# A change to a kernel

A Trainium2 kernel in raw Bass. Each change is traced through the code before it is run; then its result is given, and at the end why.

## The kernel

This version passes the check below. Parts that the changes do not touch are left out, as marked.

~~~python
from contextlib import ExitStack
import concourse.bass as bass
from concourse import mybir
ALU = mybir.AluOpType
ACT = mybir.ActivationFunctionType
AX = mybir.AxisListType
F32 = mybir.dt.float32
BF16 = mybir.dt.bfloat16
I32 = mybir.dt.int32
P = 128
DEBUG = False
def build(nc, t_in, out, dbg=None):
    N, D = t_in["x"].shape
    E = t_in["src"].shape[0]
    HID = t_in["wqkvs"].shape[1]
    LS, LT = t_in["wlr"].shape[0], t_in["wqkvs"].shape[0]
    FF = t_in["w1t"].shape[2]
    HEADS = 8
    DH = HID // HEADS
    VW = DH + 1
    KV = HID + HEADS * VW
    FC = FF // P
    T = -(-N // P)
    NP = T * P
    LAST = N - (T - 1) * P
    DUMMY = NP
    CH = 8
    CH_LOG = 3
    NB = 4
    GMAX = T + E // CH + NB
    EJ = -(-E // P)
    EL = E - (P - 1) * EJ
    JB = next(j for j in range(32, 0, -1) if EJ % (2 * j) == 0)
    DEG_CLAMP = 4095.0
    NEG = -1.0e30
    ZW = 512
    Z_STORES = 16 * (3 + -(-((E + CH) // ZW) // P))
    G = next(g for g in (5, 4, 3, 2, 1) if T % g == 0)
    SS = 64
    SC = SS // CH
    LO = 32
    HI = NP // LO
    PAIRS = -(-T // 2)
    Q = 32
    W_LOADS = 16 * (2 + LT + 2 + 1 + 6 + 2)
    ctx = ExitStack()
    with ctx:
        def sb(name, shape, dt=F32):
            return ctx.enter_context(nc.sbuf_tensor(name, shape, dt))
        def ps(name):
            return ctx.enter_context(nc.psum_tensor(name, [P, 512], F32))
        def sem(name):
            return ctx.enter_context(nc.semaphore(name))
        def dram(name, shape, dt=F32):
            return nc.dram_tensor(name, shape, dt, kind="Internal").ap()
        src_run = dram("src_run", (2 * E + CH,), I32)
        natural = dram("natural", (3, 64 * 64))
        posrec = dram("posrec", (NP, 4), I32)
        slot_ids = dram("slot_ids", (GMAX + NB, P, CH), I32)
        xtab = dram("xtab", (NP + 1, D))
        kvtab = dram("kvtab", (NP + 1, KV))
        counts = dram("counts", (2 * PAIRS, HI, P * LO), BF16)
        diff_i = sb("diff_i", [P, P], I32)
        ident = sb("ident", [P, P])
        upper = sb("upper", [P, P])
        iota64_i = sb("iota64_i", [P, P], I32)
        iota64 = sb("iota64", [P, P], BF16)
        iota8 = sb("iota8", [P, CH])
        node_i = sb("node_i", [P, T], I32)
        nodekey_i = sb("nodekey_i", [64, 64], I32)
        nodekey = sb("nodekey", [64, 64])
        zeros = sb("zeros", [P, ZW])
        posn = sb("posn", [P, T, 4], I32)
        deg_pos = sb("deg_pos", [P, T])
        off_pos = sb("off_pos", [P, T])
        inv_cnt = sb("inv_cnt", [P, T])
        chunks_f = sb("chunks_f", [32, 4])
        chunks_i = sb("chunks_i", [32, 4], I32)
        meta = sb("meta", [1, 32], I32)
        meta_f = sb("meta_f", [1, 4])
        meta_i = sb("meta_i", [1, 4], I32)
        pool_a = sb("pool_a", [P, NB * CH * KV])
        pool_b = sb("pool_b", [P, T * KV])
        dst_i = pool_b[:, 0:EJ].bitcast(I32)
        dhi_i = pool_b[:, EJ:2 * EJ].bitcast(I32)
        dhi = pool_b[:, 2 * EJ:3 * EJ]
        dlo = pool_b[:, 3 * EJ:4 * EJ]
        hot_hi = [pool_a[:, JB * 32 * u:JB * 32 * (u + 1)].bitcast(BF16).rearrange("p (j c) -> p j c", c=64) for u in range(2)]
        hot_lo = [pool_a[:, JB * 32 * (2 + u):JB * 32 * (3 + u)].bitcast(BF16).rearrange("p (j c) -> p j c", c=64) for u in range(2)]
        keys_bc = pool_a[:, 0:NP]
        greater = pool_a[:, NP:2 * NP]
        deg_nat = sb("deg_nat", [64, 64])
        off_nat = sb("off_nat", [64, 64])
        key_nat = sb("key_nat", [64, 64])
        rowsum = sb("rowsum", [64, 2])
        nat_row = sb("nat_row", [T, 3, P])
        nat_col = sb("nat_col", [P, 3, T])
        rank_f = sb("rank_f", [P, T])
        rank_i = sb("rank_i", [P, T], I32)
        rec = sb("rec", [P, T, 4], I32)
        run_at = sb("run_at", [P, 1])
        run_i = sb("run_i", [P, NB, 1], I32)
        raw = sb("raw", [P, NB, CH], I32)
        left = sb("left", [P, 1])
        valid = sb("valid", [P, CH])
# ... lines 106 to 165 left out
        NC = G
        free_a = arena[:, :, :, :].rearrange("p a t d -> p (a t d)")
        def half(base, at, n):
            return base[:, at:at + n // 2].bitcast(BF16)
        cw = P * LO // 2
# ... lines 171 to 190 left out
        SL = (T * SS + (NB - 1) * CH)
        slot_list = pool_b[:, T * D:T * D + SL].bitcast(I32)
        cq = half(pool_b, T * D + SL, 4 * Q * LO)[0:HI, :].rearrange("a (v c f) -> a v c f", v=2, c=2)
        psum = [ps(f"psum{i}") for i in range(8)]
        p_hist, p_t, p_y = psum[0:3]
        p_big = psum[4:6]
        p_turn = psum[0:2]
        p_wide = psum[2:4]
        p_f2 = psum[4:6]
        p_acc = psum[6]
        p_t2 = psum[7]
        names = """const_pool const_dve dst_free dst_ld src_ld zero_st hot_ready hot_used hist_done
            pre_ready pre_done nat_ready nat_st nat_ld nat_ldb nat_turned rec_ready rec_st pos_ld deg_ready degT_done
            cnt_ready base_done meta_ready run_ready raw_in ids_ready ids_stored xgath
            x_ready x_st w_ld w_free catp catt catc mm_done y_free
            out_ready out_st past_wait ones_ready b1_done b1_used w1_ld kv_ready kv_st d_ready e_done z_ready z_done var_ready std_done h1_ready h1_turned h1T_ready f1_done g_done f2_done hs_ready hs_turned hT_ready proj_done x1_ready x1_turned xT_ready hi_done hi_ready gelu_done fvar_ready fstd_done h_saved w_ready sum_done acc_saved o_done
            raw64_ld lists_ready lists_st halves_ready halves_turned halvesT_ready halvesT_saved hot2_ready hot2_used
            cq_used cq_ready cq_got counts_st xnat_ld x3_ready big_done dbg_s""".split()
        S = {n: sem(n) for n in names}
        raw_ld = [sem(f"raw_ld{u}") for u in range(NB)]
        ids_st = [sem(f"ids_st{u}") for u in range(NB)]
        SG, TR = [([sem(f"{w}_ids_ld{u}") for u in range(NB)], [sem(f"{w}_rows_ld{u}") for u in range(NB)],
                   sem(f"{w}_chunk_done"), sem(f"{w}_gathered")) for w in ("sage", "tran")]
        cq_st = [sem(f"cq_st{v}") for v in range(2)]
        cnt_ld = [sem(f"cnt_ld{i}") for i in range(NC)]
        def base(eng, t):
            return eng.value_load(meta[0:1, bass.ds(t, 1)], min_val=0, max_val=GMAX)
        def chunk_total(eng):
            return eng.value_load(meta[0:1, T:T + 1], min_val=NB, max_val=GMAX)
        def wait_count(eng, semaphore, count):
            eng.wait_ge(semaphore, count)
            eng.sem_inc(S["past_wait"], 1)
        block = ctx.enter_context(nc.Block())
        @block.sync
        def _(sp):
            sp.dma_start(src_run[0:E].rearrange("(a b) -> a b", a=625),
                         t_in["src"].rearrange("(a b) -> a b", a=625)).then_inc(S["src_ld"], 16)
            sp.dma_start(xtab[0:N, :], t_in["x"]).then_inc(S["src_ld"], 16)
            sp.wait_ge(S["dst_free"], 1)
            sp.dma_start(dst_i[0:P - 1, :], t_in["dst"][0:(P - 1) * EJ].rearrange("(p j) -> p j", j=EJ)).then_inc(S["dst_ld"], 16)
            sp.dma_start(dst_i[P - 1:P, 0:EL], t_in["dst"][(P - 1) * EJ:E].rearrange("(p j) -> p j", p=1)).then_inc(S["dst_ld"], 16)
            sp.wait_ge(S["const_dve"], 1)
            zi = zeros[:, :].bitcast(I32)
            n_tail = E + CH
            rows = n_tail // ZW
            for r in range(0, rows, P):
                m = min(P, rows - r)
                sp.dma_start(src_run[E + r * ZW:E + (r + m) * ZW].rearrange("(p j) -> p j", j=ZW), zi[0:m, :]).then_inc(S["zero_st"], 16)
            sp.dma_start(src_run[E + rows * ZW:2 * E + CH].rearrange("(p j) -> p j", p=1), zi[0:1, 0:n_tail - rows * ZW]).then_inc(S["zero_st"], 16)
            sp.dma_start(xtab[N:NP + 1, :], zeros[0:NP + 1 - N, 0:D]).then_inc(S["zero_st"], 16)
            sp.dma_start(kvtab[DUMMY:DUMMY + 1, :], zeros[0:1, 0:KV]).then_inc(S["zero_st"], 16)
            for tile, name in ((wlr, "wlr"), (wqkvs, "wqkvs")):
                sp.dma_start(tile[:, :, :], t_in[name].rearrange("l k n -> k l n")).then_inc(S["w_ld"], 16)
            for layer in range(LT):
                sp.dma_start(w2[:, layer, :, :], t_in["w2t"][layer].rearrange("(c k) n -> k c n", k=P)).then_inc(S["w_ld"], 16)
            for tile, name in ((wi, "wi"), (wo, "wo")):
                sp.dma_start(tile[:, :], t_in[name]).then_inc(S["w_ld"], 16)
            sp.dma_start(b1_row[:, :], t_in["b1"].rearrange("l (c k) -> (l c) k", k=P)).then_inc(S["w_ld"], 16)
            for tile, name in ((bl_bc, "bl"), (wbeta_bc, "wbeta"), (lng_bc, "lng"), (lnb_bc, "lnb")):
                flat = t_in[name].rearrange("(a l) n -> a (l n)", a=1)
                sp.dma_start(tile[:, :, :].rearrange("p l n -> p (l n)"), flat.partition_broadcast(P)).then_inc(S["w_ld"], 16)
            for tile, name in ((bqkvs_row, "bqkvs"), (b2_row, "b2")):
                sp.dma_start(tile[:, :, :], t_in[name].rearrange("(a l) n -> a l n", a=1)).then_inc(S["w_ld"], 16)
            for tile, name in ((bi_bc, "bi"), (bo_bc, "bo")):
                sp.dma_start(tile[:, :], t_in[name].partition_broadcast(P)).then_inc(S["w_ld"], 16)
            sp.wait_ge(S["nat_ready"], 1)
            for i, t in enumerate((key_nat, off_nat, deg_nat)):
# ... lines 258 to 289 left out
            def lists_by_chunk():
                with sp.Fori(0, total, NB) as g:
                    k = g // NB
                    for u in range(NB):
                        wait_count(sp, raw_ld[u], 16 * k + 16)
                        sp.sem_inc(S["raw_in"], 1)
                        wait_count(sp, S["ids_ready"], g + (u + 1))
                        sp.dma_start(slot_ids[bass.ds(g + u, 1), :, :].rearrange("a p s -> (a p) s"), ids_out[:, u, :]).then_inc(ids_st[u], 16)
                    for u in range(NB):
                        wait_count(sp, ids_st[u], 16 * k + 16)
                    sp.sem_inc(S["ids_stored"], NB)
            def lists_and_counts():
                sp.wait_ge(S["lists_ready"], 1)
                with sp.Fori(0, T) as t:
                    lo = base(sp, t)
                    with sp.Fori(lo, base(sp, t + 1)) as g:
                        at = (t * SS + (g - lo) * CH).with_bounds(min_val=0, max_val=SL - CH)
                        sp.dma_start(slot_ids[bass.ds(g, 1), :, :].rearrange("a p s -> (a p) s"), slot_list[:, bass.ds(at, CH)]).then_inc(S["lists_st"], 16)
                with sp.Fori(0, PAIRS) as k:
                    for v in range(4):
                        wait_count(sp, S["cq_ready"], 4 * k + (v + 3))
                        sp.dma_start(counts[bass.ds(2 * k, 2), :, v * Q * LO:(v + 1) * Q * LO].rearrange("c a f -> a c f"), cq[:, v % 2, :, :]).then_inc(cq_st[v % 2], 16)
                for v in range(2):
                    sp.wait_ge(cq_st[v], 16 * 2 * PAIRS)
                wait_count(sp, S["lists_st"], total * 16)
            def counts_in():
                with sp.Fori(0, LS) as layer:
                    with sp.If(layer > 0):
                        wait_count(sp, S["x_st"], layer * (16 * T))
                        wait_count(sp, S["mm_done"], layer * T)
                    sp.dma_start(xnat.rearrange("a b f -> a (b f)"), xtab[0:NP, :].rearrange("(a b) f -> a (b f)", b=LO)).then_inc(S["xnat_ld"], 16)
                    load_counts(layer)
            def load_counts(layer):
                with sp.Fori(0, T // G) as j:
                    for i in range(G):
                        n = layer * T + j * G + i
                        wait_count(sp, S["big_done"], n + 1)
                        sp.dma_start(cnt[i].rearrange("a d b -> a (d b)"), counts[bass.ds(j * G + i, 1), :, :].rearrange("c a f -> (c a) f")).then_inc(cnt_ld[i], 16)
            with sp.If(base(sp, 1) > SC):
# ... lines 329 to 334 left out
            def load_w1(layer):
                wait_count(sp, S["f1_done"], layer * T + 1)
                sp.dma_start(w1[:, :], t_in["w1t"][bass.ds(layer, 1), :, :].rearrange("a k n -> (a k) n")).then_inc(S["w1_ld"], 16)
            feed(TR, LT, load_w1)
            sp.wait_ge(S["out_st"], 16 * T)
        @block.gpsimd
        def _(pool):
            nc.gpsimd.iota(diff_i[:, :], pattern=[[1, P]], base=0, channel_multiplier=-1).then_inc(S["const_pool"], 1)
            nc.gpsimd.iota(iota64_i[:, :], pattern=[[1, P]], base=0, channel_multiplier=0).then_inc(S["const_pool"], 1)
            nc.gpsimd.iota(node_i[:, :], pattern=[[P, T]], base=0, channel_multiplier=1).then_inc(S["const_pool"], 1)
            nc.gpsimd.iota(nodekey_i[:, :], pattern=[[-1, 64]], base=4095, channel_multiplier=-64).then_inc(S["const_pool"], 1)
            pool.wait_ge(S["rec_ready"], 1)
            for t in range(T):
                pool.indirect_dma_start(posrec, bass.IndirectOffsetOnAxis(ap=rank_i[:, t:t + 1], axis=0),
                                        rec[:, t, :], None).then_inc(S["rec_st"], 16)
            pool.wait_ge(S["pos_ld"], 16)
            pool.wait_ge(S["src_ld"], 32)
            pool.wait_ge(S["zero_st"], Z_STORES)
            for t in range(T):
                pool.indirect_dma_start(x0[:, t, :], None, xtab,
                                        bass.IndirectOffsetOnAxis(ap=posn[:, t, 0:1], axis=0)).then_inc(S["xgath"], 16)
            pool.wait_ge(S["meta_ready"], 1)
            total = chunk_total(pool)
            runs = src_run.rearrange("(n a) -> n a", a=1)
            def run_by_chunk():
                with pool.Fori(0, total, NB) as g:
                    for u in range(NB):
                        wait_count(pool, S["run_ready"], g + (u + 1))
                        pool.indirect_dma_start(raw[:, u, :], None, runs,
                                                bass.IndirectOffsetOnAxis(ap=run_i[:, u, :], axis=0)).then_inc(raw_ld[u], 16)
            def gather(sems, layer, table, rows):
                ids_ld, rows_ld = sems[0:2]
                with pool.Fori(0, total, NB) as g:
                    k = (layer * total + g) // NB
                    for u in range(NB):
                        wait_count(pool, ids_ld[u], 16 * k + 16)
                        for s in range(CH):
                            pool.indirect_dma_start(rows[:, u, s, :], None, table,
                                                    bass.IndirectOffsetOnAxis(ap=ids[:, u, s:s + 1], axis=0)).then_inc(rows_ld[u], 16)
            def all_read(sems, layer):
                for u in range(NB):
                    wait_count(pool, sems[1][u], 16 * CH * ((layer + 1) * total // NB))
            def store(table, rows, ready, stored, count):
                for t in range(T):
                    wait_count(pool, ready, count * T + (t + 1))
                    pool.indirect_dma_start(table, bass.IndirectOffsetOnAxis(ap=posn[:, t, 0:1], axis=0),
                                            rows[:, t, :], None).then_inc(stored, 16)
                wait_count(pool, stored, count * (16 * T) + 16 * T)
            with pool.If(base(pool, 1) > SC):
                run_by_chunk()
                with pool.Fori(0, LS - 1) as layer:
                    gather(SG, layer, xtab, xs)
                    all_read(SG, layer)
                    store(xtab, xp, S["x_ready"], S["x_st"], layer)
                gather(SG, LS - 1, xtab, xs)
            with pool.Else():
                for t in range(T):
                    pool.indirect_dma_start(raw64[:, t, :], None, runs,
                                            bass.IndirectOffsetOnAxis(ap=posn[:, t, 1:2], axis=0)).then_inc(S["raw64_ld"], 16)
                with pool.Fori(0, LS - 1) as layer:
                    wait_count(pool, S["xnat_ld"], 16 * layer + 16)
                    store(xtab, xp, S["x_ready"], S["x_st"], layer)
            pool.wait_ge(S["x_ready"], LS * T)
            store(kvtab, kvn, S["kv_ready"], S["kv_st"], 0)
            with pool.Fori(0, LT - 1) as layer:
                gather(TR, layer, kvtab, kv)
                all_read(TR, layer)
                store(kvtab, kvn, S["kv_ready"], S["kv_st"], layer + 1)
            gather(TR, LT - 1, kvtab, kv)
            for t in range(T):
                pool.wait_ge(S["out_ready"], t // G + 1)
                m = P if t < T - 1 else LAST
                pool.indirect_dma_start(out, bass.IndirectOffsetOnAxis(ap=posn[0:m, t, 0:1], axis=0),
                                        y_all[0:m, t, :], None).then_inc(S["out_st"], 16)
        @block.vector
        def _(dve):
            nc.vector.memset(dst_i, -1).then_inc(S["dst_free"], 1)
            nc.vector.memset(zeros[:, :], 0.0).then_inc(S["const_dve"], 1)
            nc.vector.memset(floors[:, 0:LS - 1], 0.0)
            nc.vector.memset(floors[:, LS - 1:LS], -3.0e38)
            dve.wait_ge(S["const_pool"], 4)
            nc.vector.tensor_scalar(ident[:, :], diff_i[:, :], 0.0, None, ALU.is_equal)
            nc.vector.tensor_scalar(upper[:, :], diff_i[:, :], 0.0, None, ALU.is_gt)
            nc.vector.tensor_copy(iota64[:, :], iota64_i[:, :])
            nc.vector.tensor_copy(iota8[:, :], iota64_i[:, 0:CH])
            nc.vector.tensor_copy(nodekey[:, :], nodekey_i[:, :])
            dve.wait_ge(S["dst_ld"], 32)
            nc.vector.tensor_scalar(dhi_i, dst_i, 6, None, ALU.arith_shift_right)
            dve.drain()
            nc.vector.tensor_copy(dhi, dhi_i)
            nc.vector.tensor_scalar(dst_i, dst_i, 63, None, ALU.bitwise_and)
            dve.drain()
            nc.vector.tensor_copy(dlo, dst_i)
            dve.drain().then_inc(S["const_dve"], 1)
            with dve.Fori(0, EJ // (2 * JB)) as i:
                for u in range(2):
                    wait_count(dve, S["hot_used"], 2 * i + (u + 1))
                    grid = iota64[:, 0:64].unsqueeze(1).to_broadcast((P, JB, 64))
                    for hot, half in ((hot_hi, dhi), (hot_lo, dlo)):
                        ins = nc.vector.tensor_tensor(
                            hot[u], grid,
# ... lines 436 to 439 left out
            nc.vector.tensor_copy(deg_nat[:, :], p_hist[0:64, 0:64])
            nc.vector.tensor_reduce(rowsum[:, 0:1], p_hist[0:64, 0:64], AX.X, ALU.add).then_inc(S["pre_ready"], 1)
            dve.drain()
            nc.vector.tensor_scalar(key_nat[:, :], deg_nat[:, :], DEG_CLAMP, 4096.0, ALU.min, ALU.mult)
# ... lines 444 to 449 left out
            dve.drain()
            nc.vector.tensor_tensor(off_nat[:, :], off_nat[:, :], deg_nat[:, :], ALU.subtract).then_inc(S["nat_ready"], 1)
            dve.wait_ge(S["nat_ldb"], 16)
            dve.wait_ge(S["nat_turned"], 3)
# ... lines 454 to 473 left out
            nc.vector.reciprocal(inv_cnt[:, :], inv_cnt[:, :])
            dve.wait_ge(S["degT_done"], 1)
            nc.vector.tensor_reduce(chunks_f[0:T, 0:1], p_t[0:T, 0:P], AX.X, ALU.max)
            dve.drain()
            nc.vector.tensor_scalar(chunks_i[0:T, 0:1], chunks_f[0:T, 0:1], float(CH - 1), float(CH), ALU.add, ALU.max)
            dve.drain()
            nc.vector.tensor_scalar(chunks_i[0:T, 1:2], chunks_i[0:T, 0:1], CH_LOG, None, ALU.arith_shift_right)
            dve.drain()
            nc.vector.tensor_copy(chunks_f[0:T, 1:2], chunks_i[0:T, 1:2])
            dve.drain().then_inc(S["cnt_ready"], 1)
            dve.wait_ge(S["base_done"], 1)
            nc.vector.tensor_copy(meta[0:1, 0:T + 1], p_y[0:1, 0:T + 1])
            nc.vector.tensor_scalar(meta_i[0:1, 0:1], p_y[0:1, T:T + 1], float(NB - 1), None, ALU.add)
            dve.drain()
            nc.vector.tensor_scalar(meta[0:1, T:T + 1], meta_i[0:1, 0:1], -NB, None, ALU.bitwise_and)
            dve.drain().then_inc(S["meta_ready"], 1)
            def mask_by_chunk():
                with dve.Fori(0, T) as t:
                    dve.drain()
                    nc.vector.tensor_copy(left[:, :], deg_pos[:, bass.ds(t, 1)])
                    with dve.Fori(base(dve, t), base(dve, t + 1)) as g:
                        u = g % NB
                        wait_count(dve, S["raw_in"], g + 1)
                        dve.drain()
                        nc.vector.tensor_scalar(valid[:, :], iota8[:, :], left[:, 0:1], None, ALU.is_lt)
                        nc.vector.tensor_scalar(rawf[:, :], raw[:, bass.ds(u, 1), :], -float(DUMMY), None, ALU.add)
                        dve.drain()
                        nc.vector.tensor_scalar(left[:, :], left[:, :], -float(CH), None, ALU.add)
                        nc.vector.tensor_tensor(rawf[:, :], rawf[:, :], valid[:, :], ALU.mult)
                        wait_count(dve, S["ids_stored"], g + 1)
                        dve.drain()
                        nc.vector.tensor_scalar(ids_out[:, bass.ds(u, 1), :], rawf[:, :], float(DUMMY), None, ALU.add).then_inc(S["ids_ready"], 1)
            def sage_output(t, layer):
                wait_count(dve, S["mm_done"], layer * T + t + 1)
                nc.vector.tensor_tensor(part[:, :], p_y[:, 0:D], bl_bc[:, bass.ds(layer, 1), :], ALU.add)
                dve.drain()
                nc.vector.tensor_scalar(xp[:, bass.ds(t, 1), :], part[:, :], floors[:, bass.ds(layer, 1)], None, ALU.max)
                dve.drain().then_inc(S["x_ready"], 1)
            def sage_by_gather():
                with dve.Fori(0, LS) as layer:
                    with dve.Fori(0, T) as t:
                        dve.drain()
                        nc.vector.memset(agg[:, :], 0.0)
                        with dve.Fori(base(dve, t), base(dve, t + 1)) as g:
                            wait_count(dve, SG[3], layer * total + g + 1)
                            dve.drain()
                            nc.vector.tensor_reduce(part[:, :], xs[:, bass.ds(g % NB, 1), :, :].rearrange("p u s d -> p d (u s)"),
                                                    AX.X, ALU.add).then_inc(SG[2], 1)
                            dve.drain()
                            nc.vector.tensor_tensor(agg[:, :], agg[:, :], part[:, :], ALU.add)
# ... lines 524 to 561 left out
            def sage_by_counts():
                with dve.Fori(0, LS) as layer:
                    wait_count(dve, S["xnat_ld"], 16 * layer + 16)
                    for c in range(3):
                        nc.vector.tensor_copy(x3[:, :, c, :], xnat)
                        dve.drain()
                        if c < 2:
                            nc.vector.tensor_tensor(xnat, xnat, x3[:, :, c, :], ALU.subtract)
                            dve.drain()
                    dve.drain().then_inc(S["x3_ready"], 1)
                    with dve.Fori(0, T // G) as j:
                        for i in range(G):
                            t = j * G + i
                            wait_count(dve, S["big_done"], layer * T + t + (NC + 1))
                            nc.vector.tensor_reduce(agg[:, :], p_big[i % 2][:, 0:3 * D].rearrange("p (c f) -> p f c", c=3), AX.X, ALU.add)
                            dve.drain()
                            nc.vector.tensor_scalar(cat[:, 0:D], agg[:, :], inv_cnt[:, bass.ds(t, 1)], None, ALU.mult)
                            nc.vector.tensor_copy(cat[:, D:2 * D], xp[:, bass.ds(t, 1), :])
                            dve.drain().then_inc(S["catp"], 1)
                            sage_output(t, layer)
            dve.wait_ge(S["xgath"], 16 * T)
            nc.vector.tensor_copy(xp.rearrange("p t d -> p (t d)"), x0[:, :, :].rearrange("p t d -> p (t d)"))
            total = chunk_total(dve)
            dve.drain()
            with dve.If(base(dve, 1) > SC):
                mask_by_chunk()
                sage_by_gather()
            with dve.Else():
                build_counts()
                sage_by_counts()
            dve.drain()
            flat = x0[:, :, :].rearrange("p t d -> p (t d)")
            nc.vector.tensor_tensor(flat, flat, xp.rearrange("p t d -> p (t d)"), ALU.add)
# ... lines 595 to 645 left out
            def weigh(g, ql):
                u, v = g % NB, g % 2
                wait_count(dve, S["e_done"], ql + 1)
                nc.vector.tensor_tensor(wv[:, bass.ds(v, 1), 0:CH, :].rearrange("p a s (h w) -> p (a s) h w", w=VW),
                                        kv[:, bass.ds(u, 1), :, HID:KV].rearrange("p u s (h w) -> p (u s) h w", w=VW),
                                        expo[:, bass.ds(v, 1), :, 0:CH].rearrange("p a h s -> p (a s) h").unsqueeze(3).to_broadcast((P, CH, HEADS, VW)),
                                        ALU.mult).then_inc(TR[2], 1)
                wait_count(dve, S["sum_done"], ql + 1)
                nc.vector.tensor_tensor(wv[:, bass.ds(v, 1), CH, :].rearrange("p a (h w) -> p (a h) w", w=VW),
                                        p_acc[:, 0:HEADS * VW].rearrange("p (h w) -> p h w", w=VW),
                                        expo[:, bass.ds(v, 1), :, CH:CH + 1].rearrange("p a h s -> p (a h) s").to_broadcast((P, HEADS, VW)),
                                        ALU.mult).then_inc(S["w_ready"], 1)
            def attend(j, layer):
                first = base(dve, j * G)
# ... lines 660 to 718 left out
            def new_states(j, m):
                wait_count(dve, S["f2_done"], m * G + G)
                for i in range(G):
                    nc.vector.tensor_tensor(hs[:, i, :], p_f2[i // 4][:, i % 4 * P:(i % 4 + 1) * P], h1[:, i, :], ALU.add)
                dve.drain().then_inc(S["hs_ready"], 1)
                nc.vector.tensor_copy(h_all[:, bass.ds(j * G, G), :], hs[:, :, :])
                dve.drain().then_inc(S["h_saved"], 1)
# ... lines 726 to 755 left out
        def _(act):
            act.wait_ge(S["meta_ready"], 1)
            def run_starts():
                act.sem_inc(S["ids_stored"], NB)
                with act.Fori(0, T) as t:
                    act.drain()
                    nc.scalar.activation(run_at[:, :], off_pos[:, bass.ds(t, 1)], ACT.Copy)
                    with act.Fori(base(act, t), base(act, t + 1)) as g:
                        wait_count(act, S["ids_stored"], g + 1)
                        act.drain()
                        nc.scalar.activation(run_i[:, bass.ds(g % NB, 1), :], run_at[:, :], ACT.Copy).then_inc(S["run_ready"], 1)
                        nc.scalar.activation(run_at[:, :], run_at[:, :], ACT.Copy, bias=float(CH))
            def counts_out():
                for k in range(PAIRS):
                    act.wait_ge(S["halves_turned"], k + 1)
                    nc.scalar.copy(halvesT[:, k, :, :].rearrange("p c d -> p (c d)"), psum[k % 2][:, 0:2 * P]).then_inc(S["halvesT_ready"], 1)
                act.sem_inc(S["cq_ready"], 2)
                with act.Fori(0, PAIRS) as k:
                    for v in range(4):
# ... lines 775 to 780 left out
                        for b in range(4):
                            nc.scalar.copy(cq[:, v % 2, b // 2, b % 2 * 512:(b % 2 + 1) * 512], psum[4 * (v % 2) + b][0:HI, :])
                        act.drain().then_inc(S["cq_ready"], 1)
            def turned_cats():
                with act.Fori(0, LS * T) as n:
                    wait_count(act, S["catt"], n + 1)
                    nc.scalar.copy(catT[:, :], p_t[:, 0:P]).then_inc(S["catc"], 1)
# ... lines 788 to 795 left out
            act.drain().then_inc(S["std_done"], 1)
            def turned(src, dst, name_in, name_out, m):
                for i in range(G):
                    wait_count(act, S[name_in], m * G + (i + 1))
                    nc.scalar.copy(dst[:, i * P:(i + 1) * P], src[i % 2][:, 0:P]).then_inc(S[name_out], 1)
            def projections(j, n0):
                for i in range(G):
                    wait_count(act, S["proj_done"], n0 + (i + 1))
                    ts = bass.ds(j * G + i, 1)
                    p = p_wide[i % 2]
                    nc.scalar.activation(q_all[:, ts, :], p[:, 0:HID], ACT.Copy, scale=float(DH) ** -0.5)
                    nc.scalar.activation(kvn[:, ts, 0:HID], p[:, HID:2 * HID], ACT.Copy)
                    nc.scalar.activation(kvn[:, ts, HID:KV].rearrange("p a (h w) -> p (a h) w", w=VW)[:, :, 0:DH],
                                         p[:, 2 * HID:3 * HID].rearrange("p (h w) -> p h w", w=DH), ACT.Copy)
                    nc.scalar.activation(r_all[:, ts, :], p[:, 3 * HID:4 * HID], ACT.Copy)
                    act.drain().then_inc(S["kv_ready"], 1)
# ... lines 812 to 859 left out
        def _(pe):
# ... lines 861 to 864 left out
            with pe.Fori(0, EJ // (2 * JB)) as i:
                for u in range(2):
                    wait_count(pe, S["hot_ready"], 2 * i + (u + 1))
                    for j in range(JB):
                        mm = nc.tensor.matmul(p_hist[0:64, 0:64], hot_hi[u][:, j, :], hot_lo[u][:, j, :], start=False, stop=False)
                    mm.then_inc(S["hot_used"], 1)
            nc.tensor.matmul(p_hist[0:64, 0:64], zb, zb, start=False, stop=True).then_inc(S["hist_done"], 1)
            pe.wait_ge(S["pre_ready"], 1)
            nc.tensor.matmul(p_y[0:64, 0:1], upper[0:64, 0:64], rowsum[:, 0:1], start=True, stop=True).then_inc(S["pre_done"], 1)
            pe.wait_ge(S["nat_ld"], 48)
            for i in range(3):
                nc.tensor.transpose(p_t[:, i * T:(i + 1) * T], nat_row[:, i, :], ident[0:T, 0:T]).then_inc(S["nat_turned"], 1)
            pe.wait_ge(S["deg_ready"], 1)
            nc.tensor.transpose(p_t[0:T, 0:P], deg_pos[:, :], ident[:, :]).then_inc(S["degT_done"], 1)
            pe.wait_ge(S["cnt_ready"], 1)
            nc.tensor.matmul(p_y[0:1, 0:T + 1], chunks_f[0:T, 1:2], upper[0:T, 0:T + 1], start=True, stop=True).then_inc(S["base_done"], 1)
            pe.wait_ge(S["w_ld"], W_LOADS)
            def product(layer, n):
                wait_count(pe, S["catp"], n + 1)
                nc.tensor.transpose(p_t[:, 0:P], cat[:, :], ident[:, :]).then_inc(S["catt"], 1)
                wait_count(pe, S["catc"], n + 1)
                nc.tensor.matmul(p_y[:, 0:D], catT[:, :], wlr[:, bass.ds(layer, 1), :], start=True, stop=True).then_inc(S["mm_done"], 1)
            def count_edges():
                pe.wait_ge(S["halves_ready"], 1)
                for k in range(PAIRS):
                    if k >= 2:
                        pe.wait_ge(S["halvesT_ready"], k - 1)
                    for c in range(2):
                        tr = nc.tensor.transpose(psum[k % 2][:, c * P:(c + 1) * P], halves[:, c, 2 * k:2 * k + 2, :].rearrange("p t s -> p (t s)"), ident[:, :])
                    tr.then_inc(S["halves_turned"], 1)
                pe.sem_inc(S["hot2_used"], 2)
                with pe.Fori(0, PAIRS) as k:
                    for v in range(4):
                        wait_count(pe, S["hot2_ready"], 4 * k + (v + 1))
                        wait_count(pe, S["cq_ready"], 4 * k + (v + 1))
                        for d in range(Q):
                            for c in range(2):
# ... lines 902 to 905 left out
            def aggregate():
                pe.sem_inc(S["big_done"], NC)
                with pe.Fori(0, LS) as layer:
                    wait_count(pe, S["x3_ready"], layer + 1)
                    with pe.Fori(0, T // G) as j:
                        for i in range(G):
                            n = layer * T + j * G + i
                            wait_count(pe, cnt_ld[i], (layer * (T // G) + j) * 16 + 16)
                            for b in range(LO):
                                mm = nc.tensor.matmul(p_big[i % 2][:, 0:3 * D], cnt[i][:, :, b], x3[:, b, :, :].rearrange("a c f -> a (c f)"),
                                                      start=(b == 0), stop=(b == LO - 1))
                            mm.then_inc(S["big_done"], 1)
                            if i:
                                product(layer, n - 1)
                        product(layer, layer * T + j * G + (G - 1))
            pe.wait_ge(S["meta_ready"], 1)
            with pe.If(base(pe, 1) > SC):
                with pe.Fori(0, LS) as layer:
                    with pe.Fori(0, T) as t:
                        product(layer, layer * T + t)
            with pe.Else():
                count_edges()
                aggregate()
            nc.tensor.transpose(p_t2[:, 0:LT * FC], b1_row[:, :], ident[0:LT * FC, 0:LT * FC]).then_inc(S["b1_done"], 1)
            pe.wait_ge(S["ones_ready"], 1)
            pe.sem_inc(S["acc_saved"], 1)
            nc.tensor.matmul(p_acc[:, 0:HEADS * VW], ident[:, :], zeros[:, 0:HEADS * VW], start=True, stop=True).then_inc(S["sum_done"], 1)
            def turn(states, name_in, name_out, copied, m, rows=P):
                wait_count(pe, S[name_in], m + 1)
                for i in range(G):
                    if i >= 2:
                        wait_count(pe, S[copied], m * G + (i - 1))
                    nc.tensor.transpose(p_turn[i % 2][0:rows, 0:P], states[:, i, 0:rows], ident[:, :]).then_inc(S[name_out], 1)
            def project(layer, m):
                turn(hs, "hs_ready", "hs_turned", "hT_ready", m)
                for i in range(G):
                    wait_count(pe, S["hT_ready"], m * G + (i + 1))
                    if i >= 2:
                        wait_count(pe, S["kv_ready"], m * G + (i - 1))
                    nc.tensor.matmul(p_wide[i % 2][:, :], ones_row[:, :], bqkvs_row[:, bass.ds(layer, 1), :], start=True, stop=False)
                    nc.tensor.matmul(p_wide[i % 2][:, :], hT[:, i * P:(i + 1) * P], wqkvs[:, bass.ds(layer, 1), :],
                                     start=False, stop=True).then_inc(S["proj_done"], 1)
            def column(i, width):
                return p_f2[i // 4][:, i % 4 * P:i % 4 * P + width]
            with pe.Fori(0, T // G) as j:
                turn(y, "x1_ready", "x1_turned", "xT_ready", j, rows=D)
                for i in range(G):
                    wait_count(pe, S["xT_ready"], j * G + (i + 1))
                    nc.tensor.matmul(column(i, HID), h1T[0:D, i * P:(i + 1) * P], wi[:, :], start=True, stop=True).then_inc(S["hi_done"], 1)
                project(0, j)
            def outer(i, layer, m):
                wait_count(pe, S["g_done"], m * G + (i + 1))
                nc.tensor.matmul(column(i, HID), ones_row[:, :], b2_row[:, bass.ds(layer, 1), :], start=True, stop=False)
                for c in range(FC):
                    mm = nc.tensor.matmul(column(i, HID), gT[:, i % 2, c, :], w2[:, bass.ds(layer, 1), c, :], start=False, stop=(c == FC - 1))
                mm.then_inc(S["f2_done"], 1)
            total = chunk_total(pe)
            with pe.Fori(0, LT) as layer:
                wait_count(pe, S["w1_ld"], 16 * layer + 16)
                with pe.Fori(0, T // G) as j:
# ... lines 966 to 988 left out
                    with pe.Else():
                        turn(hs, "hs_ready", "hs_turned", "hT_ready", m + T // G)
                        for i in range(G):
                            wait_count(pe, S["hT_ready"], (m + T // G) * G + (i + 1))
                            nc.tensor.matmul(column(i, D), hT[:, i * P:(i + 1) * P], wo[:, :], start=True, stop=True).then_inc(S["o_done"], 1)
def kernel(**inputs):
    import numpy as np
# ... lines 996 to 1014 left out
    arrays, t_in = {}, {}
    for name, v in given.items():
        v = np.ascontiguousarray(v)
        arrays["in_" + name] = v
        t_in[name] = nc.dram_tensor("in_" + name, v.shape, mb.dt.from_np(v.dtype), kind="ExternalInput").ap()
    out = nc.dram_tensor("out_0", a["x"].shape, mb.dt.float32, kind="ExternalOutput").ap()
    dbg = nc.dram_tensor("dbg", (256, 128, 8), mb.dt.int32, kind="ExternalOutput").ap() if DEBUG else None
# ... lines 1022 to 1025 left out
~~~

## The check

Each version is built for the chip and then run in the instruction-level simulator with its race detector on. The run must end, and the outputs must be finite and agree with the reference within bounds. A version can fail by a data race, a semaphore race, a deadlock, NaN or inf, wrong values, a read of memory that it has not written, or a refusal by the build. The simulator fills memory that was never written with NaN and refuses most reads of bytes that still belong to an earlier tile. The race detector takes semaphore waits and drains, with what follows from them, as order. Queue order serves between TensorE's matmuls and transposes, except in the row-tile case below; on another engine it does not order a compute instruction's write after an earlier compute instruction's read, whatever the distance. It also counts as data races, when nothing orders them, two engines on one PSUM bank and 32-partition quadrant, reads included; two matmuls from different row tiles of one tiling mode into one bank and quadrant; and two Pool instructions in which different Q7 cores both read or both write the same 16 partitions, the cores being counted from each operand's start partition. A wait on an engine's compute instruction covers its earlier compute instructions. Most reads of SBUF or PSUM bytes last written under another tensor's name are refused, padding included.

## Change 1, to the kernel above

~~~diff
--- before.py
+++ after.py
@@ -53,7 +53,7 @@
             return ctx.enter_context(nc.semaphore(name))
         def dram(name, shape, dt=F32):
             return nc.dram_tensor(name, shape, dt, kind="Internal").ap()
-        src_run = dram("src_run", (2 * E + CH,), I32)
+        src_run = dram("src_run", (2 * E + CH + P,), I32)
         natural = dram("natural", (3, 64 * 64))
         posrec = dram("posrec", (NP, 4), I32)
         slot_ids = dram("slot_ids", (GMAX + NB, P, CH), I32)
@@ -85,6 +85,16 @@
         dhi_i = pool_b[:, EJ:2 * EJ].bitcast(I32)
         dhi = pool_b[:, 2 * EJ:3 * EJ]
         dlo = pool_b[:, 3 * EJ:4 * EJ]
+        dnext = pool_b[:, 4 * EJ:5 * EJ].bitcast(I32)
+        src_i = pool_b[:, 5 * EJ:6 * EJ].bitcast(I32)
+        s_a, s_b, s_m, s_n = (pool_a[:, P * i:P * i + P] for i in range(4))
+        s_at, s_bt = (pool_a[0:64, P * i:P * i + P] for i in (4, 5))
+        s_next = pool_a[0:64, 6 * P:6 * P + 64]
+        s_before = pool_a[:, 7 * P:8 * P]
+        s_col = pool_a[:, 8 * P:8 * P + 8]
+        s_place = pool_a[:, 8 * P + 8:8 * P + 9].bitcast(I32)
+        s_src = pool_a[:, 8 * P + 9:8 * P + 10].bitcast(I32)
+        disorder = sb("disorder", [P, 2])
         hot_hi = [pool_a[:, JB * 32 * u:JB * 32 * (u + 1)].bitcast(BF16).rearrange("p (j c) -> p j c", c=64) for u in range(2)]
         hot_lo = [pool_a[:, JB * 32 * (2 + u):JB * 32 * (3 + u)].bitcast(BF16).rearrange("p (j c) -> p j c", c=64) for u in range(2)]
         keys_bc = pool_a[:, 0:NP]
@@ -205,7 +215,8 @@
             x_ready x_st w_ld w_free catp catt catc mm_done y_free
             out_ready out_st past_wait ones_ready b1_done b1_used w1_ld kv_ready kv_st d_ready e_done z_ready z_done var_ready std_done h1_ready h1_turned h1T_ready f1_done g_done f2_done hs_ready hs_turned hT_ready proj_done x1_ready x1_turned xT_ready hi_done hi_ready gelu_done fvar_ready fstd_done h_saved w_ready sum_done acc_saved o_done
             raw64_ld lists_ready lists_st halves_ready halves_turned halvesT_ready halvesT_saved hot2_ready hot2_used
-            cq_used cq_ready cq_got counts_st xnat_ld x3_ready big_done dbg_s""".split()
+            next_ld src_i_ld disorder_ready disorder_done s_hot s_turned s_copied s_product s_placed s_stored
+            cq_ready counts_st xnat_ld x3_ready big_done dbg_s""".split()
         S = {n: sem(n) for n in names}
         raw_ld = [sem(f"raw_ld{u}") for u in range(NB)]
         ids_st = [sem(f"ids_st{u}") for u in range(NB)]
@@ -215,6 +226,8 @@
         cnt_ld = [sem(f"cnt_ld{i}") for i in range(NC)]
         def base(eng, t):
             return eng.value_load(meta[0:1, bass.ds(t, 1)], min_val=0, max_val=GMAX)
+        def disordered(eng):
+            return eng.value_load(meta[0:1, 30:31], min_val=0, max_val=E)
         def chunk_total(eng):
             return eng.value_load(meta[0:1, T:T + 1], min_val=NB, max_val=GMAX)
         def wait_count(eng, semaphore, count):
@@ -229,6 +242,10 @@
             sp.wait_ge(S["dst_free"], 1)
             sp.dma_start(dst_i[0:P - 1, :], t_in["dst"][0:(P - 1) * EJ].rearrange("(p j) -> p j", j=EJ)).then_inc(S["dst_ld"], 16)
             sp.dma_start(dst_i[P - 1:P, 0:EL], t_in["dst"][(P - 1) * EJ:E].rearrange("(p j) -> p j", p=1)).then_inc(S["dst_ld"], 16)
+            sp.dma_start(dnext[0:P - 1, :], t_in["dst"][1:(P - 1) * EJ + 1].rearrange("(p j) -> p j", j=EJ)).then_inc(S["next_ld"], 16)
+            sp.dma_start(dnext[P - 1:P, 0:EL - 1], t_in["dst"][(P - 1) * EJ + 1:E].rearrange("(p j) -> p j", p=1)).then_inc(S["next_ld"], 16)
+            sp.dma_start(src_i[0:P - 1, :], t_in["src"][0:(P - 1) * EJ].rearrange("(p j) -> p j", j=EJ)).then_inc(S["src_i_ld"], 16)
+            sp.dma_start(src_i[P - 1:P, 0:EL], t_in["src"][(P - 1) * EJ:E].rearrange("(p j) -> p j", p=1)).then_inc(S["src_i_ld"], 16)
             sp.wait_ge(S["const_dve"], 1)
             zi = zeros[:, :].bitcast(I32)
             n_tail = E + CH
@@ -380,6 +397,11 @@
                     pool.indirect_dma_start(table, bass.IndirectOffsetOnAxis(ap=posn[:, t, 0:1], axis=0),
                                             rows[:, t, :], None).then_inc(stored, 16)
                 wait_count(pool, stored, count * (16 * T) + 16 * T)
+            with pool.If(disordered(pool) > 0):
+                with pool.Fori(0, EJ) as j:
+                    wait_count(pool, S["s_placed"], j + 1)
+                    pool.indirect_dma_start(runs, bass.IndirectOffsetOnAxis(ap=s_place, axis=0), s_src, None).then_inc(S["s_stored"], 16)
+                    wait_count(pool, S["s_stored"], 16 * j + 16)
             with pool.If(base(pool, 1) > SC):
                 run_by_chunk()
                 with pool.Fori(0, LS - 1) as layer:
@@ -408,7 +430,9 @@
                                         y_all[0:m, t, :], None).then_inc(S["out_st"], 16)
         @block.vector
         def _(dve):
-            nc.vector.memset(dst_i, -1).then_inc(S["dst_free"], 1)
+            nc.vector.memset(dst_i, -1)
+            nc.vector.memset(src_i, 0)
+            nc.vector.memset(dnext, 1 << 20).then_inc(S["dst_free"], 1)
             nc.vector.memset(zeros[:, :], 0.0).then_inc(S["const_dve"], 1)
             nc.vector.memset(floors[:, 0:LS - 1], 0.0)
             nc.vector.memset(floors[:, LS - 1:LS], -3.0e38)
@@ -419,6 +443,12 @@
             nc.vector.tensor_copy(iota8[:, :], iota64_i[:, 0:CH])
             nc.vector.tensor_copy(nodekey[:, :], nodekey_i[:, :])
             dve.wait_ge(S["dst_ld"], 32)
+            dve.wait_ge(S["next_ld"], 32)
+            nc.vector.memset(disorder[:, 1:2], 1.0)
+            nc.vector.tensor_tensor(dhi, dst_i, dnext, ALU.is_gt)
+            dve.drain()
+            nc.vector.tensor_reduce(disorder[:, 0:1], dhi, AX.X, ALU.add)
+            dve.drain().then_inc(S["disorder_ready"], 1)
             nc.vector.tensor_scalar(dhi_i, dst_i, 6, None, ALU.arith_shift_right)
             dve.drain()
             nc.vector.tensor_copy(dhi, dhi_i)
@@ -483,6 +513,7 @@
             dve.drain().then_inc(S["cnt_ready"], 1)
             dve.wait_ge(S["base_done"], 1)
             nc.vector.tensor_copy(meta[0:1, 0:T + 1], p_y[0:1, 0:T + 1])
+            nc.vector.tensor_copy(meta[0:1, 30:31], p_y[0:1, 64:65])
             nc.vector.tensor_scalar(meta_i[0:1, 0:1], p_y[0:1, T:T + 1], float(NB - 1), None, ALU.add)
             dve.drain()
             nc.vector.tensor_scalar(meta[0:1, T:T + 1], meta_i[0:1, 0:1], -NB, None, ALU.bitwise_and)
@@ -579,6 +610,46 @@
                             nc.vector.tensor_copy(cat[:, D:2 * D], xp[:, bass.ds(t, 1), :])
                             dve.drain().then_inc(S["catp"], 1)
                             sage_output(t, layer)
+            def place_edges():
+                dve.wait_ge(S["src_i_ld"], 32)
+                nc.vector.tensor_copy(s_next, off_nat[:, :])
+                nc.vector.tensor_scalar(s_before, diff_i[:, :], 0.0, None, ALU.is_lt)
+                nc.vector.tensor_scalar(s_col[:, 4:5], diff_i[:, 0:1], -1.0, float(2 * E + CH), ALU.mult, ALU.add)
+                with dve.Fori(0, EJ) as j:
+                    at = bass.ds(j, 1)
+                    dve.drain()
+                    nc.vector.tensor_scalar(s_a[:, 0:64], iota64[:, 0:64], dhi[:, at], None, ALU.is_equal)
+                    nc.vector.tensor_scalar(s_b[:, 0:64], iota64[:, 0:64], dlo[:, at], None, ALU.is_equal)
+                    nc.vector.tensor_copy(s_src, src_i[:, at])
+                    nc.vector.tensor_scalar(s_col[:, 2:3], dhi[:, at], 0.0, None, ALU.is_ge)
+                    nc.vector.tensor_scalar(s_col[:, 3:4], dhi[:, at], 0.0, s_col[:, 4:5], ALU.is_lt, ALU.mult)
+                    dve.drain().then_inc(S["s_hot"], 1)
+                    wait_count(dve, S["s_turned"], j + 1)
+                    nc.vector.tensor_copy(s_at, psum[1][0:64, 0:P])
+                    nc.vector.tensor_copy(s_bt, psum[1][0:64, P:2 * P])
+                    dve.drain().then_inc(S["s_copied"], 1)
+                    wait_count(dve, S["s_product"], j + 1)
+                    nc.vector.tensor_copy(s_n, psum[4][:, 0:P])
+                    nc.vector.tensor_tensor(s_b[:, 64:128], psum[2][:, 0:64], s_b[:, 0:64], ALU.mult)
+                    dve.drain()
+                    nc.vector.tensor_tensor(s_m, psum[3][:, 0:P], s_n, ALU.mult)
+                    nc.vector.tensor_reduce(s_col[:, 0:1], s_b[:, 64:128], AX.X, ALU.add)
+                    dve.drain()
+                    nc.vector.tensor_tensor(s_m, s_m, s_before, ALU.mult)
+                    dve.drain()
+                    nc.vector.tensor_reduce(s_col[:, 1:2], s_m, AX.X, ALU.add)
+                    dve.drain()
+                    nc.vector.tensor_tensor(s_col[:, 0:1], s_col[:, 0:1], s_col[:, 1:2], ALU.add)
+                    dve.drain()
+                    nc.vector.tensor_tensor(s_col[:, 0:1], s_col[:, 0:1], s_col[:, 2:3], ALU.mult)
+                    dve.drain()
+                    nc.vector.tensor_tensor(s_place, s_col[:, 0:1], s_col[:, 3:4], ALU.add)
+                    nc.vector.tensor_tensor(s_next, s_next, psum[5][0:64, 0:64], ALU.add)
+                    dve.drain().then_inc(S["s_placed"], 1)
+                    wait_count(dve, S["s_stored"], 16 * j + 16)
+            with dve.If(disordered(dve) > 0):
+                place_edges()
+            dve.drain()
             dve.wait_ge(S["xgath"], 16 * T)
             nc.vector.tensor_copy(xp.rearrange("p t d -> p (t d)"), x0[:, :, :].rearrange("p t d -> p (t d)"))
             total = chunk_total(dve)
@@ -877,6 +948,8 @@
             pe.wait_ge(S["deg_ready"], 1)
             nc.tensor.transpose(p_t[0:T, 0:P], deg_pos[:, :], ident[:, :]).then_inc(S["degT_done"], 1)
             pe.wait_ge(S["cnt_ready"], 1)
+            pe.wait_ge(S["disorder_ready"], 1)
+            nc.tensor.matmul(p_y[0:1, 64:65], disorder[:, 0:1], disorder[:, 1:2], start=True, stop=True)
             nc.tensor.matmul(p_y[0:1, 0:T + 1], chunks_f[0:T, 1:2], upper[0:T, 0:T + 1], start=True, stop=True).then_inc(S["base_done"], 1)
             pe.wait_ge(S["w_ld"], W_LOADS)
             def product(layer, n):
@@ -919,6 +992,16 @@
                                 product(layer, n - 1)
                         product(layer, layer * T + j * G + (G - 1))
             pe.wait_ge(S["meta_ready"], 1)
+            with pe.If(disordered(pe) > 0):
+                with pe.Fori(0, EJ) as j:
+                    wait_count(pe, S["s_hot"], j + 1)
+                    nc.tensor.transpose(psum[1][0:64, 0:P], s_a[:, 0:64], ident[:, :])
+                    nc.tensor.transpose(psum[1][0:64, P:2 * P], s_b[:, 0:64], ident[:, :]).then_inc(S["s_turned"], 1)
+                    wait_count(pe, S["s_copied"], j + 1)
+                    nc.tensor.matmul(psum[2][:, 0:64], s_at, s_next, start=True, stop=True)
+                    nc.tensor.matmul(psum[3][:, 0:P], s_at, s_at, start=True, stop=True)
+                    nc.tensor.matmul(psum[4][:, 0:P], s_bt, s_bt, start=True, stop=True)
+                    nc.tensor.matmul(psum[5][0:64, 0:64], s_a[:, 0:64], s_b[:, 0:64], start=True, stop=True).then_inc(S["s_product"], 1)
             with pe.If(base(pe, 1) > SC):
                 with pe.Fori(0, LS) as layer:
                     with pe.Fori(0, T) as t:
~~~

### Trace

1. The hunks, in order.
   - `src_run` grows by `P` words.
   - New views: `dnext` (`pool_b` columns 4EJ to 5EJ), `src_i` (5EJ to 6EJ), the `s_*` views in `pool_a` columns 0 to 8P+10, and a new tensor `disorder` [P, 2].
   - The names list loses `cq_used` and `cq_got` and gains ten semaphores.
   - `disordered(eng)` loads `meta[0, 30]`.
   - SP: four loads, on `next_ld` and `src_i_ld`, two each.
   - Pool: a conditional scatter into `runs`.
   - Vector: two memsets, the disorder sum, a copy to `meta[0, 30]`, and `place_edges` under an `If`.
   - PE: one matmul to `p_y` column 64, and a conditional loop on `psum[1]` to `psum[5]`.

2. Shapes. `HEADS = 8`, the `w=VW` views and the 512-wide projection into one bank (4·HID) give HID = 128, DH = 16, VW = 17 and KV = 264. `cat` is turned whole into `p_t[:, 0:P]`, so D = 64. `pool_a` has 4·8·264 = 8448 columns, and the views end at 1034. `pool_b` has T·264. E and T are not printed as numbers; 6·EJ must fit T·264. For illustration, E = 100000 and T = 25 give EJ = 782 and 6·EJ = 4692 of 6600. Semaphores: about a hundred names plus 4 + 4 + 20 + 2 + NC stay under the 256 on the core, of which some are reserved. The printed lines use neither removed name; parts of `count_edges` and `counts_out` are left out and nothing is guessed about them.

3. Which side of `disordered(...) > 0` does the check run? The kernel before the change takes neighbour lists as consecutive words of `src_run` from `off_pos` (`off_nat` is built from the degrees), and `src_run` is a straight copy of `src`. That gives right results only when the edges are grouped by ascending `dst`. It passes, so the inputs are sorted, apart from freak cases. The sum of `dst_i > dnext` must then come out 0.

4. Does it come out 0? Row p of `dnext` holds dst[p·EJ + 1 ...], one ahead of `dst_i`. The last partition has EL - 1 loaded values; the rest stay at `1 << 20`. Its padding in `dst_i` is -1. Last real edge: dst[E-1] > 1048576 is 0; padding: -1 > 1048576 is 0. Rows of `dnext` come from the memset covered by `dst_free`, now attached to the third memset, and a wait on it covers the earlier two. `dst_ld` and `next_ld` at 32 each cover both loads. The sum is 0 for sorted edges.

5. Is `dhi` disturbed? The comparison writes `dhi`, a drain follows, the reduce reads it, and a drain precedes `tensor_copy(dhi, dhi_i)`. `memset(disorder[:, 1:2], 1.0)` precedes the drain that raises `disorder_ready`. Closed.

6. The total on PE: `pe.wait_ge(S["disorder_ready"], 1)`, then a K = 128 matmul to `p_y[0:1, 64:65]`, then the old matmul to columns 0 to T with `start=True`. The second clears the bank's bits, not the data, as the Trainium skill's PSUM page says, so column 64 keeps its value. `base_done` on the second covers the first. Vector copies the value to `meta[0, 30]` before the drains that end in `meta_ready`. `meta` has 32 columns, and index T must stay below 30; T = 25 would do. Pool, PE and Vector load the value after `meta_ready` or that drain. All read 0 and skip the three loops, consistently, so no engine waits on another's skipped loop.

7. Skipped code must still build. `tensor_tensor(s_b[:, 64:128], psum[2]..., s_b...)` has one PSUM input; `s_m` takes `psum[3]` and the SBUF copy `s_n`. The indirect DMA has an int32 index column and an int32 source column in SBUF. Matmul operands are all SBUF, with outputs inside 512 columns. `s_col` as a [P, 1] scalar with an immediate is of a form that the Vector engine takes. No printed line shows a refusal.

8. Would the scatter loop have been ordered, had it run? PE waits `s_hot`, Vector `s_turned` and `s_product`, Pool `s_placed`, and Vector `s_stored` at 16j + 16 before rewriting `s_place`. Values for j = 0: 1, 1, 1, 1, 16; for j = 781: 782 and 12512. It closes, and it is not on the run path.

9. Now the loads that the branch consumes. SP issues, without condition, `sp.dma_start(src_i[0:P - 1, :], ...).then_inc(S["src_i_ld"], 16)` and its tail. Who waits on `src_i_ld`? The only line is `dve.wait_ge(S["src_i_ld"], 32)`, the first line of `place_edges`. `place_edges` is called only under `with dve.If(disordered(dve) > 0)`. With the value 0 of step 4, nobody waits. Unchanged left-out lines cannot wait on a semaphore that is new in this change.

10. Is that memory used again? `src_i` is `pool_b[:, 5EJ:6EJ]`, and `pool_b` is reused. With the illustrative numbers it is columns 3910 to 4692. `slot_list` spans T·D = 1600 to 1600 + SL, with SL = 25·64 + 24 = 1624, so to 3224; `cq` follows for 4·32·32/2 = 2048 columns, to 5272, on partitions 0 to HI. ScalarE writes `cq` with `nc.scalar.copy(cq[:, v % 2, ...], ...)`. That covers all of `src_i`'s columns there. For a smaller EJ the range falls in `slot_list` or in the area below it. `pool_b`'s size T·KV also matches the node table [P, T, KV] that `kvn` is stored from later, though the line defining `kvn` is left out.

11. Could something else order the `src_i` DMA before those writes? Candidates are later waits on SP's DMAs: `zero_st`, `w_ld`, `nat_ld`, `pos_ld`. They count other DMAs; that alone does not settle whether they cover the `src_i` loads. The Trainium skill's DMA page says completion is not FIFO per issuing engine, and that two DMAs through the same queue are not ordered; the ordering available is the DMA's own completion semaphore. `dst_ld` at 32 counts the two `dst_i` loads only. `next_ld` has an unconditional wait, so `dnext` closes; `src_i_ld` has none. The memset before the DMA is ordered by `dst_free`, but that is the other side.

12. In time the load would land long before the later writes, so the values would probably be right; the fault is in the ordering, which the detector judges by waits.

13. Remaining places: the longer `src_run` leaves its last P words unwritten, but the zero fill still reaches 2E + CH and gathers stay below that, since `off_pos` is at most E. `Z_STORES` is unchanged because no zero store was added. Both close.

14. Weighing: the build and the sorted-edge values look sound. The only fault found is the unawaited `src_i` load on the sorted path, with later writers of the same `pool_b` bytes. It does not hang on the schedule, since no wait exists on that path at all. What remains uncertain is whether the detector links same-queue DMAs more strongly than the Trainium skill does, and the exact overlap for the real E. The forecast is a data race on `pool_b` between the `src_i` DMA write and a later write.

Verdict before the run: it fails with a data race (chance of passing: 21 in 100).

### Result

The version failed with a semaphore race.

~~~text
SemaphoreRace: The program ends on core 0 but no engine of the core is ordered after these semaphore increments. Wait for each on core 0 before the program ends (a plain Pool drain also waits for Pool's own DMAs):
  semaphore $186 src_i_ld: SP (I-59) (incremented it to 16), SP (I-60) (incremented it to 32)
~~~

## Trying a fix

Step 9 found it: I-59 and I-60 are SP's two `src_i` loads, raising `src_i_ld` ($186) to 16 and 32, and its only wait sits in the skipped `place_edges`. A repair puts that wait on both paths; beside `next_ld`'s it also precedes the later `pool_b` writers of step 10.

~~~diff
--- before.py
+++ after.py
@@ -445,4 +445,5 @@
             dve.wait_ge(S["dst_ld"], 32)
             dve.wait_ge(S["next_ld"], 32)
+            dve.wait_ge(S["src_i_ld"], 32)
             nc.vector.memset(disorder[:, 1:2], 1.0)
             nc.vector.tensor_tensor(dhi, dst_i, dnext, ALU.is_gt)
@@ -612,5 +613,4 @@
                             sage_output(t, layer)
             def place_edges():
-                dve.wait_ge(S["src_i_ld"], 32)
                 nc.vector.tensor_copy(s_next, off_nat[:, :])
                 nc.vector.tensor_scalar(s_before, diff_i[:, :], 0.0, None, ALU.is_lt)
~~~

Vector now waits for `src_i_ld` at 32 on every path, before any signal that admits a later writer of `pool_b`. SP issues both loads after `dst_free` alone, so the wait closes no cycle. The ten new semaphores hold no other increment left without a wait on the sorted path. The remaining risk is a fault that the end-of-program report hid, such as a wrong value; it weighs little. Chance of passing: 88 in 100.

The patched version passed the check.

The run confirms that an unconditional wait on `src_i_ld` closes the fault; the patched version was not run on a chip. It is a cure: Vector's wait now covers the loads on both paths. A wait just before `with dve.If(disordered(dve) > 0)` would also stand on both paths. That the early wait precedes every later `pool_b` writer rests partly on left-out lines.

## Why change 1 failed

The deciding rule comes from the message: some engine of the core must be ordered after each DMA's semaphore increment before the program ends. A wait inside a branch serves only the path that takes it. Before the change these lines needed no such wait, because neither the loads nor the semaphore existed.

On a chip the harm is unclear and not run. The Trainium skill's page on DMA says that the full completion count tells that data has landed, and on the sorted path nobody waited for that of `src_i_ld`. Whether any overlap is reached depends on lines not printed. The loads are issued early, so landing late is unlikely.

The trace in hindsight. Step 9 found the exact cause: "With the value 0 of step 4, nobody waits." The error came in step 14 and the verdict, which forecast a data race on `pool_b` from the overlap that step 10 had worked out with illustrative numbers for E and T. Step 14 says "It does not hang", but never weighs the semaphore class, although the check lists semaphore races. Two increments without a wait on the skipped path held for any E, while the overlap needed unprinted shapes, so the certain fault should have come first. The old SP code showed the pattern: it ends with `sp.wait_ge(S["out_st"], 16 * T)`.

Step 3's ground, that passing implies sorted edges, is borne out indirectly by the message: a taken branch would have waited on `src_i_ld`. The patched version passed with no further fault behind the first.

To carry over. When a change issues a DMA unconditionally but places its only semaphore wait inside a runtime `If`, check the path that skips it: this checker refuses a DMA's increments that no engine is ordered after by the program's end, before any overlap of bytes needs to be shown.
